# DLRM-style tower: embedding gathers, three Strassen matrix stages, pooling, and top MLP

A Trainium2 kernel in raw Bass, and a series of changes to it. Each change is traced through the code, then its result is given.

Pool gathers embedding rows, the PE and the Vector engine turn them so that features lie on partitions, and three Strassen-Winograd stages, a pooled output stage and a small top MLP follow. In the matrix stages each fp32 operand is split into a high and a low fp32r part in `XO` or `WO`, the Scalar engine writing the high part and the Vector engine the low part, and the PE sums three products per tile into a `PS` bank. A common step number t counts groups of products ("quarters"); the Scalar and Vector loops run over t and place evacuations, operand sums, row turns and register loads at fixed steps. The buffers of `XR` are reused for staging, operands, results and setup scratch. All ordering between engines is by hand-placed semaphore counts such as `x_hi`, `x_lo`, `w_lo`, `quarter`, `turned`, `sums` and `setup_done`.

## The kernel

This version passes the check below. Parts that the changes do not touch are left out, as marked.

~~~python
from contextlib import ExitStack
import concourse.bass as bass
from concourse import mybir
FP32 = mybir.dt.float32
FP32R = mybir.dt.float32r
INT32 = mybir.dt.int32
ALU = mybir.AluOpType
ACT = mybir.ActivationFunctionType
AX = mybir.AxisListType
P = 128
B = 512
F = 8
H = 1024
KT = H // P
Q = 4
QC = H // Q
GROUPS = B // 32
BT = B // P
D1, D2, DENSE = 512, 256, 16
DG = 32
TOP1_PIECES = D1 // P
SLOTS = 8
PAIR_SLOTS = SLOTS - 2
SLOT_BUF = [0, 1, 4, 5, 6, 7, 6, 7]
T0_BUF, T1_BUF = 0, 1
ROW_BUF, SETUP_BUF = 2, 7
V_BUF, Z_BUF, TOP_BUF, LAST_BUF = 4, 5, 6, 7
BN1, BN2, BA1, BO1, BA2, BO2, BT1, BT2, W3 = 0, 8, 16, 24, 32, 40, 48, 52, 54
COLS = 56
C_ROW4, C_ROW, C_FIELD, C_BUF = 0, 8, 16, 24
CONSTS = 32
I_TILE, I_PICK, I_GROUP = 0, BT * F, BT * F + SLOTS
INTS = I_GROUP + GROUPS * F
P1, P2, Q5, Q6, Q7, P4, Q3 = range(7)
ORDER = [(P1, P2, Q5, Q6, Q7, P4, Q3), (P1, P2, Q5, Q3, Q6, Q7, P4), (P1, P2, Q5, Q6, Q7, P4, Q3)]
BANK_A, BANK_B = 4, 0
IDLE_PRODUCTS = 18
def bank_of(m):
    return (m + 4) % 8
STAGE_ENTRY = [0, 7, 14]
STAGE_HALVES = [1, 1, 2]
OZ, Z, TOP = 28, 32, 40
ENTRIES = 42
QUARTERS_OF = [4] * OZ + [8] * (Z - OZ) + [4] * (ENTRIES - Z)
Z_PARTS = [(6, 0, 0), (6, 1, 0), (7, 0, 0), (7, 1, 0), (7, 1, 1), (7, 0, 1), (6, 1, 1), (6, 0, 1)]
KEPT_X = (Z + 4, Z + 5)
def x_slot(e):
    return 4 * (e % 2) if e < Z + 4 else 4 * ((e + 1) % 2)
FIRST = [sum(QUARTERS_OF[:e]) for e in range(ENTRIES + 1)]
QUARTERS = FIRST[ENTRIES]
PIECES = QUARTERS // 2 + 1
DENSE_K = 8 * KT + TOP1_PIECES
def half_batch(i):
    return slice(256 * i, 256 * i + 256)
def stage_of(e):
    return 0 if e < 7 else 1 if e < 14 else 2
def product_of(e):
    s = stage_of(e)
    return ORDER[s][(e - STAGE_ENTRY[s]) // STAGE_HALVES[s]]
def half_of(e):
    s = stage_of(e)
    return (e - STAGE_ENTRY[s]) % STAGE_HALVES[s]
def last_half(e):
    return half_of(e) == STAGE_HALVES[stage_of(e)] - 1
def entry_of(s, j, half=0):
    return STAGE_ENTRY[s] + ORDER[s].index(j) * STAGE_HALVES[s] + half
def matrix_of(e):
    return stage_of(e) + half_of(e)
LOADED = {P1: (0, 0), P2: (1, 0), Q7: (0, 1), Q3: (1, 1)}
ADDED = {Q5: (0, 1), Q6: (1, 1), Q7: (1, 1), P4: (1, 0)}
R_SLOT = 4
R_PIECES = [2 * e + h for s in range(3) for j in ORDER[s] if j in (P2, Q7, Q3) for half in range(STAGE_HALVES[s])
# ... lines 73 to 82 left out
RAW_LOADED, W_SUMMED = {}, {}
# ... lines 84 to 92 left out
def x_done(e, kk):
    return x0_done(1, 2 * e + kk) if e < 2 else 8 + 2 * (e - 2 - sum(e >= i for i in KEPT_X)) + kk + 1
def x0_done(h, pair):
    return 4 * h + pair + 1
KEPT = [{P1: "C11", P2: "C22", Q6: "C12", Q7: "C22"}, {P1: "C11", Q5: "C22", Q6: "C12"},
        {P1: "C11", Q6: "C12", Q7: "C22"}]
COMBINED = [{P2: ("C11", 9, 10), Q7: ("C22", 2, 3), Q3: ("C12", 1, 1)},
            {P2: ("C11", 2, 3), Q6: ("C12", 2, 3), Q7: ("C22", 1, 2)},
            {P2: ("C11", 2, 3), Q7: ("C22", 2, 3), Q3: ("C12", 1, 1)}]
S1, S3, S2, S4 = range(4)
def kept_count(s, j, m):
    return 4 * (sum(len(KEPT[i]) for i in range(s)) + list(KEPT[s]).index(j)) + m + 1
def ev_count(s, which, m):
    return 12 * s + 4 * [c for c, _, _ in COMBINED[s].values()].index(which) + m + 1
def combined_in(t, step):
    found = []
    for e in range(OZ):
        if last_half(e):
            s, j = stage_of(e), product_of(e)
            for m in range(4):
                if j in COMBINED[s] and FIRST[e] + m + COMBINED[s][j][1 + step] == t:
                    found.append((s, j, m))
    return found
SUMS_AT = {
    (0, S1, 0): (4, 5), (0, S2, 0): (7, 8), (0, S3, 0): (11, 12), (0, S4, 0): (14, 15),
    (1, S1, 0): (28, 29), (1, S3, 0): (30, 31), (1, S2, 0): (32, 33), (1, S4, 0): (34, 36),
    (2, S1, 0): (65, 67), (2, S1, 1): (68, 71), (2, S3, 0): (72, 74), (2, S2, 0): (75, 76),
    (2, S3, 1): (76, 77), (2, S2, 1): (79, 80), (2, S4, 0): (81, 82), (2, S4, 1): (83, 84),
}
SUMS = sorted((t, key, i) for key, at in SUMS_AT.items() for i, t in enumerate(at))
SUM_COUNT = {(*key, i): n + 1 for n, (t, key, i) in enumerate(SUMS)}
SPLIT_AT = {1: (2, 3), 2: (2, 3), 13: (2, 3), TOP: (0, 1)}
TURNS_AT = {1: (3, 4), 2: (13, 15, 17, 19), 3: (22, 23, 25, 27), 4: (35, 37, 39, 41),
            5: (55, 56, 59, 60), 6: (95, 99, 103, 107), 7: (111, 112, 117, 119)}
def sum_done(s, which, half, kk):
    return max(SUM_COUNT[s, which, half, i] for i in range(2)) if s == 0 else SUM_COUNT[s, which, half, kk]
def dlrm_tower(nc, table, ints, weights, cols, consts, identity, dense_t, w_dense, out, zero_row):
    table_quarters = table.rearrange("v (q c) -> (v q) c", q=Q)
    with ExitStack() as ctx:
        def sb(name, shape, dt):
            return ctx.enter_context(nc.sbuf_tensor(name, shape, dt))
        def sem(name):
            return ctx.enter_context(nc.semaphore(name))
        XR = sb("XR", [P, 8, KT, B], FP32)
        XO = sb("XO", [P, 8, 2, B], FP32R)
        WO = sb("WO", [P, 2, 2, 1024], FP32R)
        WR = sb("WR", [P, 7, 1024], FP32)
        ident = sb("ident", [P, P], FP32R)
        col = sb("col", [P, COLS], FP32)
        rows0 = sb("rows0", [P, 2, BT], INT32)
        rows = sb("rows", [P, SLOTS - 1, GROUPS], INT32)
        rows_rest = sb("rows_rest", [P, BT, F], INT32)
        tab = sb("tab", [P, 8], INT32)
        inv = sb("inv", [P, 1], FP32)
        wti = sb("wti", [P, 2], FP32)
        final_bias = sb("final_bias", [P, KT], FP32)
        PS = ctx.enter_context(nc.psum_tensor("PS", [P, KT, B], FP32))
        XO_f = XO[:, :, :, :].rearrange("p k s b -> p k s b")
        WO_t = WO[:, :, :, :].rearrange("p r s (m k c) -> p r s m k c", m=2, k=4)
        def flat(buf):
            return XR[:, buf, :, :].rearrange("p k b -> p (k b)")
        setup_f = flat(SETUP_BUF)
        at = [0]
        def scratch(n):
            at[0] += n
            return setup_f[:, at[0] - n:at[0]]
        int_in = scratch(INTS).bitcast(INT32)
# ... lines 160 to 163 left out
        prod_t = scratch(2 * BT * F)
        rows_f = scratch((SLOTS - 1) * GROUPS)
        rows0_f = scratch(2 * BT)
        hot = scratch(SLOTS * F)
        in_pair, rest, is_not, wx, tmp8 = (scratch(F) for _ in range(5))
        both = scratch(2 * PAIR_SLOTS * F)
# ... lines 170 to 175 left out
        cnt = scratch(1)
        prods = scratch((SLOTS - 1) * GROUPS * F)
        def rest_tile(b):
            k = 2 * (b % 2)
            return XR[:, V_BUF + b // 2, k:k + 2, :].rearrange("p k b -> p (k b)")
        Lf = flat(LAST_BUF)
        dense_raw = Lf[0:3 * DG, 0:B + D1]
        dense_x, dense_w = XO[0:3 * DG, KT - 1, 0, :], XO[0:3 * DG, KT - 1, 1, :]
        h2 = [Lf[:, 2 * B + B * k:3 * B + B * k] for k in range(D2 // P)]
        y_sb = Lf[0:1, 4 * B:5 * B]
        ints_in, consts_in, ident_in_done, cols_in, dense_in, out_done = (
            sem(n) for n in ("ints_in", "consts_in", "ident_in", "cols_in", "dense_in", "out_done"))
        chain = sem("chain")
        rows0_ready, rows1_ready, rows2_ready, ident_ready, setup_done = (
            sem(n) for n in ("rows0_ready", "rows1_ready", "rows2_ready", "ident_ready", "setup_done"))
        x0_in = [sem(f"x0_in{b}") for b in range(BT)]
        x0_turned, x0_raw = sem("x0_turned"), sem("x0_raw")
        x1_in = [sem(f"x1_in{b}") for b in range(2)]
        x1_turned, x1_raw = sem("x1_turned"), sem("x1_raw")
        raw_in = [sem(f"raw_in{r}") for r in range(7)]
        w_sum = [sem(f"w_sum{r}") for r in range(7)]
        w_hi, w_lo = sem("w_hi"), sem("w_lo")
        x_hi, x_lo = sem("x_hi"), sem("x_lo")
        quarter = sem("quarter")
        field_in = {(s, h): sem(f"field_in{s}_{h}") for s in range(2, SLOTS) for h in range(2)}
        field1_in = [sem(f"field1_in{i}") for i in range(2)]
        turned = sem("turned")
        t1_sum, t1_copy, sums = sem("t1_sum"), sem("t1_copy"), sem("sums")
        kept, dve_ev, pair_sums = sem("kept"), sem("dve_ev"), sem("pair_sums")
        c_out = {c: sem(f"{c}_out") for c in ("C11", "C12", "C21", "C22")}
        or_out, zr_ready, z_out = sem("or_out"), sem("zr_ready"), sem("z_out")
        rest_in = [sem(f"rest_in{b}") for b in range(BT)]
        z_part, rest_turned, rest_added = sem("z_part"), sem("rest_turned"), sem("rest_added")
        dense_zero, dense_hi, dense_lo = sem("dense_zero"), sem("dense_hi"), sem("dense_lo")
        top1_out, top_hi, top_lo = sem("top1_out"), sem("top_hi"), sem("top_lo")
        top2_done, h2_ready, y_done, y_ready = (sem(n) for n in ("top2_done", "h2_ready", "y_done", "y_ready"))
        def turned_count(slot, h):
            return 2 if slot == 1 else 4 * (slot - 2) + 2 * h + 4
        def staging(slot, h):
            if (slot, h) == (6, 0):
                return flat(3)[:, 0:8 * QC]
            if slot in (6, 7):
                return flat({(6, 1): 4, (7, 0): 5, (7, 1): 4}[slot, h])[:, 8 * QC:16 * QC]
            if slot == 5:
                return flat(2 + h)[:, 0:8 * QC]
            return flat({1: 4, 2: 5, 3: 6, 4: 7}[slot])[:, 8 * QC * h:8 * QC * (h + 1)]
        def z_place(k):
            return (k + 4) % 8
        def source(e, kk, regs):
            k = 2 * kk
            if e < OZ:
# ... lines 227 to 252 left out
        BIAS = [BN1, BN2, BA1]
        FUNC = [ACT.Relu, ACT.Tanh, ACT.Relu]
# ... lines 255 to 257 left out
        def x0_bank(pair):
            return PS[:, pair, :].rearrange("p (k b) -> p k b", k=2)
        def pair_regs(eng, slots):
            return {s: eng.value_load(tab[0:1, s - 2:s - 1], min_val=0, max_val=7) for s in slots}
        def k_half(e, kh):
            return 1 - kh if stage_of(e) == 2 else kh
# ... lines 264 to 276 left out
        def quadrant_rows(block, kh):
            return weights[block:block + 2, :, 512 * kh:512 * (kh + 1)].rearrange("m p c -> p m c")
# ... lines 279 to 323 left out
        def _(pool):
            pool.wait_ge(rows0_ready, 1)
            for b in range(BT):
                pool.indirect_dma_start(flat(ROW_BUF)[:, H * b:H * (b + 1)], None, table,
                                        bass.IndirectOffsetOnAxis(ap=rows0[:, 0, b:b + 1], axis=0))\
                    .then_inc(x0_in[b], 16)
            for b in range(2):
                pool.indirect_dma_start(staging(1, 0)[:, H * b:H * (b + 1)], None, table,
                                        bass.IndirectOffsetOnAxis(ap=rows0[:, 1, b:b + 1], axis=0))\
                    .then_inc(x1_in[b], 16)
            def gather_half(slot, h, groups=range(8)):
                to = staging(slot, h)
                for g in groups:
                    pool.indirect_dma_start(
                        to[:, QC * g:QC * (g + 1)], None, table_quarters,
                        bass.IndirectOffsetOnAxis(ap=rows[:, slot - 1, 8 * h + g:8 * h + g + 1], axis=0),
                    ).then_inc(field_in[slot, h], 16)
            def gather_quarter(i):
                for g in range(4 * i, 4 * i + 4):
                    pool.indirect_dma_start(
                        staging(1, 1)[:, QC * g:QC * (g + 1)], None, table_quarters,
                        bass.IndirectOffsetOnAxis(ap=rows[:, 0, 8 + g:9 + g], axis=0)).then_inc(field1_in[i], 16)
            def add_quadrant(n, split):
                e, h, slot = n // 2, n % 2, raw_slot(n)
                kh, mh = ADDED[product_of(e)]
                kh = k_half(e, kh)
                if n // 2 == entry_of(0, Q6):
                    pool.wait_ge(t1_copy, h + 1)
                elif split is None:
                    pool.wait_ge(raw_in[slot], RAW_LOADED[n])
                else:
                    pool.wait_ge(w_lo, split + 1)
                pool.dma_start(raw_piece(slot), quadrant_rows(8 * matrix_of(e) + 4 * mh + 2 * h, kh),
                               accum_op=ALU.add).then_inc(w_sum[slot], 16)
            def add_piece(s, j, h, half=0):
                e = entry_of(s, j, half)
                before = None if j == Q7 else entry_of(s, {Q5: P1, Q6: Q5, P4: Q6}[j], half)
                add_quadrant(2 * e + h, None if before is None else 2 * before + h)
            pool.wait_ge(rows1_ready, 1)
            for i in range(2):
                gather_quarter(i)
            for h in range(2):
                add_piece(0, Q6, h)
            pool.wait_ge(rows2_ready, 1)
            gather_half(2, 0)
            for h in range(2):
                add_piece(0, Q7, h)
            gather_half(2, 1, range(4))
            for h in range(2):
                add_piece(0, P4, h)
            gather_half(2, 1, range(4, 8))
            gather_half(3, 0)
            gather_half(3, 1)
            pool.wait_ge(setup_done, 1)
            gather_half(4, 0)
            for h in range(2):
# ... lines 380 to 385 left out
            for h in range(2):
                add_piece(1, P4, h)
            pool.wait_ge(sums, sum_done(1, S4, 0, 1))
            pool.wait_ge(x_lo, x_done(entry_of(1, Q7), 1))
            for h in range(2):
                gather_half(5, h)
            for half in range(2):
                for h in range(2):
                    add_piece(2, Q5, h, half)
            pool.wait_ge(turned, turned_count(5, 1))
            gather_half(6, 0)
            for j in (Q6, Q7, P4):
                for half in range(2):
                    for h in range(2):
                        add_piece(2, j, h, half)
            pool.wait_ge(x_lo, x_done(entry_of(2, Q6, 0), 1))
            pool.wait_ge(sums, sum_done(2, S4, 0, 1))
            gather_half(6, 1)
            pool.wait_ge(x_lo, x_done(entry_of(2, Q6, 1), 1))
            pool.wait_ge(sums, sum_done(2, S4, 1, 1))
            gather_half(7, 0)
            pool.wait_ge(turned, turned_count(6, 1))
            gather_half(7, 1)
            pool.wait_ge(x_lo, x_done(entry_of(2, Q3, 1), 1))
            for f in range(F):
                for b in range(BT):
                    if f:
                        pool.wait_ge(rest_in[b], 16 * f)
                    pool.indirect_dma_start(
                        rest_tile(b), None, table,
# ... lines 416 to 420 left out
        def _(act):
# ... lines 422 to 435 left out
            def split_x(e, kk):
                if e in KEPT_X:
                    return
                act.wait_ge(quarter, FIRST[e - 1])
                s1 = x_slot(e) + 2 * kk
                scale = 1.0
                if e < OZ:
                    s, j, half = stage_of(e), product_of(e), half_of(e)
                    if j in (Q5, Q6, Q7, Q3):
                        act.wait_ge(sums, sum_done(s, {Q5: S1, Q6: S2, Q7: S3, Q3: S4}[j], half, kk))
                    elif s == 0:
                        act.wait_ge(x1_raw, x0_done(0, 3))
                        act.wait_ge(turned, turned_count(1, 1))
                    elif s == 1:
                        act.wait_ge(c_out[{P1: "C11", P2: "C12", P4: "C22"}[j]], 2 * kk + 2)
                    else:
                        for c in ("C12", "C22") if j == P1 else ("C11", "C21"):
                            act.wait_ge(c_out[c], 8)
                        act.wait_ge(turned, turned_count((4 if j == P4 else 2) + half, 1))
                    if j in (Q6, Q7):
                        scale = -1.0
                elif e < Z:
                    act.wait_ge(turned, turned_count(6 + (e - OZ) // 2, 1))
                elif e < TOP:
                    matrix, kh, _ = Z_PARTS[e - Z]
                    act.wait_ge(pair_sums if matrix == 6 else or_out, 4 * kh + 2 * kk + 2)
                else:
                    act.wait_ge(rest_added if e == TOP else z_out, 2 * kk + 2)
                nc.scalar.activation(XO[:, s1:s1 + 2, 0, :], source(e, kk, regs), ACT.Copy, scale=scale)\
                    .then_inc(x_hi, 1)
# ... lines 466 to 472 left out
            def evacuate(t):
                e = max(i for i in range(ENTRIES) if FIRST[i] <= t)
                m = t - FIRST[e]
                if e < OZ:
                    s, j = stage_of(e), product_of(e)
                    if not last_half(e):
                        return
                    if j in KEPT[s]:
                        act.wait_ge(quarter, t + 1)
                        if e == 0:
                            act.wait_ge(x0_turned, x0_done(1, 3))
                        elif s == 2 and j == P1:
                            act.wait_ge(turned, turned_count(5, 0))
                        bank = (BANK_B if j in (P2, Q5) else BANK_A) + m
                        nc.scalar.activation(place(s, KEPT[s][j], m), PS[:, bank, :], ACT.Copy).then_inc(kept, 1)
                    elif j == P4:
                        act.wait_ge(quarter, t + 1)
                        if s == 0:
                            act.wait_ge(sums, sum_done(0, S4, 0, 0))
                        if s == 2:
                            act.wait_ge(turned, turned_count(6, 0))
                        nc.scalar.activation(place(s, "C21", m), PS[:, BANK_A + m, :], FUNC[s],
                                             bias=bias_of(s, "C21", m)).then_inc(c_out["C21"], 1)
                elif e == Z - 1:
                    act.wait_ge(quarter, t + 1)
                    if m == 0:
                        act.wait_ge(pair_sums, KT)
                    nc.scalar.activation(XR[:, 3, m, :], PS[:, bank_of(m), :], ACT.Relu,
                                         bias=col[:, BO1 + m:BO1 + m + 1])\
                        .then_inc(or_out, 1)
                elif e == TOP + 1:
                    act.wait_ge(quarter, t + 1)
                    nc.scalar.activation(XR[:, TOP_BUF, m, :], PS[:, bank_of(m), :], ACT.Relu,
                                         bias=col[:, BT1 + m:BT1 + m + 1])\
                        .then_inc(top1_out, 1)
                    act.wait_ge(top1_out, m + 1)
                    nc.scalar.activation(XO[:, 4 + m, 0, :], XR[:, TOP_BUF, m, :], ACT.Copy).then_inc(top_hi, 1)
            split_w(0)
            split_w(1)
# ... lines 512 to 537 left out
            for e in range(ENTRIES):
                n_q = QUARTERS_OF[e]
                split_at = SPLIT_AT.get(e, (1, 2))
                for m in range(n_q):
# ... lines 542 to 555 left out
                            nc.scalar.activation(XR[:, 1, 2 * pair:2 * pair + 2, half_batch(0)], x0_bank(pair),
                                                 ACT.Copy).then_inc(x1_raw, 1)
                    if t:
                        evacuate(t - 1)
                    activate_later(t)
                    if t == 4:
                        for h in range(2):
                            act.wait_ge(t1_sum, h + 1)
                            nc.scalar.activation(WR[:, 2 + h, :], WR[:, h, :], ACT.Copy).then_inc(t1_copy, 1)
                    if t == 24:
                        act.wait_ge(setup_done, 1)
                        regs.update(pair_regs(act, range(2, SLOTS)))
            evacuate(QUARTERS - 1)
            for n in range(D2 // P):
                act.wait_ge(top2_done, n + 1)
                nc.scalar.activation(h2[n], PS[:, n, :], ACT.Relu, bias=col[:, BT2 + n:BT2 + n + 1])\
                    .then_inc(h2_ready, 1)
            act.wait_ge(y_done, 1)
            nc.scalar.activation(y_sb, PS[0:1, 2, :], ACT.Copy).then_inc(y_ready, 1)
        @block.vector
        def _(dve):
            links = [0]
            def link(ins):
                links[0] += 1
                ins.then_inc(chain, 1)
                dve.wait_ge(chain, links[0])
            V_ = nc.vector
            gf = "p (g f) -> p g f"
            sf = "p (s f) -> p s f"
            hot_sf = hot.rearrange(sf, f=F)
            row4_gf = row4.rearrange(gf, f=F)
            row_bf = row_t.rearrange(gf, f=F)
            dve.wait_ge(ints_in, 16)
            dve.wait_ge(consts_in, 16)
            V_.tensor_tensor(hot_sf, int_in[:, I_PICK:I_PICK + SLOTS].unsqueeze(2).broadcast_to([P, SLOTS, F]),
                             cst[:, C_FIELD:C_FIELD + F].unsqueeze(1).broadcast_to([P, SLOTS, F]), ALU.is_equal)
            link(V_.tensor_tensor(row_bf, int_in[:, I_TILE:I_TILE + BT * F].rearrange(gf, f=F),
                                  cst[:, C_ROW:C_ROW + F].unsqueeze(1).broadcast_to([P, BT, F]), ALU.add))
            for s in range(2):
                last = V_.tensor_tensor(prod_t[:, BT * F * s:BT * F * (s + 1)].rearrange(gf, f=F), row_bf,
                                        hot_sf[:, s, :].unsqueeze(1).broadcast_to([P, BT, F]), ALU.mult)
            link(last)
            link(V_.tensor_reduce(rows0_f, prod_t.rearrange(gf, f=F), AX.X, ALU.add))
            V_.tensor_copy(rows0[:, :, :].rearrange("p s b -> p (s b)"), rows0_f).then_inc(rows0_ready, 1)
            link(V_.scalar_tensor_tensor(out=row4_gf, in0=int_in[:, I_GROUP:I_GROUP + GROUPS * F].rearrange(gf, f=F),
                                         scalar=float(Q), in1=cst[:, C_ROW4:C_ROW4 + F].unsqueeze(1)
                                         .broadcast_to([P, GROUPS, F]), op0=ALU.mult, op1=ALU.add))
            def slot_rows(first, n):
# ... lines 604 to 610 left out
                return V_.tensor_copy(rows[:, first - 1:first - 1 + n, :].rearrange("p s g -> p (s g)"), rows_f[:, a:b])
            slot_rows(1, 1).then_inc(rows1_ready, 1)
            dve.wait_ge(ident_in_done, 16)
            V_.tensor_copy(ident[:, :], ident_in).then_inc(ident_ready, 1)
            def split_w(n):
                dve.wait_ge(w_hi, n + 1)
                V_.tensor_tensor(WO[:, n % 2, 1, :], WR[:, raw_slot(n), :], WO[:, n % 2, 0, :].bitcast(FP32),
                                 ALU.subtract).then_inc(w_lo, 1)
            def x0_lo(h, pair):
                dve.wait_ge(x_hi, x0_done(h, pair))
                k = slice(2 * pair, 2 * pair + 2)
                V_.tensor_tensor(XO[:, k, 1, half_batch(h)], x0_bank(pair),
                                 XO[:, k, 0, half_batch(h)].bitcast(FP32), ALU.subtract).then_inc(x_lo, 1)
            split_w(0)
            split_w(1)
            slot_rows(2, 6).then_inc(rows2_ready, 1)
            for h in range(2):
                x0_lo(h, 0)
                x0_lo(h, 1)
                if h:
                    for i in range(2):
                        dve.wait_ge(raw_in[2 + i], 16)
                        V_.tensor_tensor(WR[:, i, :], WR[:, i, :], WR[:, 2 + i, :], ALU.add).then_inc(t1_sum, 1)
                x0_lo(h, 2)
                x0_lo(h, 3)
            def setup_rest():
                V_.tensor_reduce(in_pair, hot[:, 2 * F:].rearrange("p (s f) -> p f s", f=F), AX.X, ALU.max)
                link(V_.tensor_tensor(is_not, hot[:, 0:F], hot[:, F:2 * F], ALU.max))
                V_.tensor_scalar(wx, is_not, -1.0, 1.0, ALU.mult, ALU.add)
                link(V_.tensor_scalar(rest, in_pair, -1.0, 1.0, ALU.mult, ALU.add))
                V_.tensor_reduce(cnt, rest, AX.X, ALU.add)
                link(V_.tensor_tensor(wx, wx, rest, ALU.mult))
                V_.scalar_tensor_tensor(out=prod_t[:, 0:BT * F].rearrange(gf, f=F), in0=row_bf, scalar=-float(zero_row),
                                        in1=wx.unsqueeze(1).broadcast_to([P, BT, F]), op0=ALU.add, op1=ALU.mult)
                link(V_.tensor_scalar(cnt, cnt, 1.0, float(PAIR_SLOTS // 2), ALU.mult, ALU.add))
                V_.tensor_scalar(rows_rest[:, :, :], prod_t[:, 0:BT * F].rearrange(gf, f=F), 1.0, float(zero_row), ALU.mult, ALU.add)
                V_.reciprocal(inv[:, :], cnt)
                for j in range(2):
                    V_.tensor_tensor(both[:, j * PAIR_SLOTS * F:(j + 1) * PAIR_SLOTS * F].rearrange(sf, f=F),
                                     hot_sf[:, 2:, :], hot_sf[:, j, :].unsqueeze(1).broadcast_to([P, PAIR_SLOTS, F]),
                                     ALU.mult)
                    V_.tensor_tensor(wt_prod[:, j * F:(j + 1) * F], hot_sf[:, j, :], rest, ALU.mult)
                V_.tensor_copy(buf_f, cst[:, C_BUF:C_BUF + PAIR_SLOTS])
                link(V_.tensor_tensor(tmp8, hot_sf[:, 0, :], hot_sf[:, 1, :], ALU.mult))
                V_.tensor_reduce(sel, both.rearrange("p (n f) -> p n f", f=F), AX.X, ALU.add)
                V_.tensor_reduce(wt, wt_prod.rearrange("p (n f) -> p n f", f=F), AX.X, ALU.add)
                link(V_.tensor_reduce(same, tmp8, AX.X, ALU.add))
                for j, t_buf in enumerate((T0_BUF, T1_BUF)):
                    link(V_.tensor_scalar(buf_d, buf_f, -1.0, float(t_buf), ALU.mult, ALU.add))
                    link(V_.tensor_tensor(buf_d, buf_d, sel[:, j * PAIR_SLOTS:(j + 1) * PAIR_SLOTS], ALU.mult))
                    if j == 0:
                        V_.tensor_scalar(same, same, -1.0, 1.0, ALU.mult, ALU.add)
                    else:
                        V_.tensor_tensor(wt[:, 0:1], wt[:, 0:1], same, ALU.mult)
                    link(V_.tensor_tensor(buf_f, buf_f, buf_d, ALU.add))
                V_.tensor_copy(tab[:, 0:PAIR_SLOTS], buf_f)
                V_.tensor_scalar(wti[:, :], wt, inv[:, 0:1], None, ALU.mult)
                dve.wait_ge(cols_in, 16)
                link(V_.scalar_tensor_tensor(out=final_bias[:, :], in0=col[:, BA2:BA2 + KT], scalar=2.0,
                                             in1=col[:, BO2:BO2 + KT], op0=ALU.mult, op1=ALU.add))
                V_.tensor_scalar(final_bias[:, :], final_bias[:, :], inv[:, 0:1], None, ALU.mult).then_inc(setup_done, 1)
            def split_x(e, kk):
                if e in KEPT_X:
                    return
                s1 = x_slot(e) + 2 * kk
                dve.wait_ge(x_hi, x_done(e, kk))
                hi, lo = XO[:, s1:s1 + 2, 0, :].bitcast(FP32), XO[:, s1:s1 + 2, 1, :]
                if e < OZ and product_of(e) in (Q6, Q7):
                    V_.scalar_tensor_tensor(out=lo, in0=source(e, kk, regs), scalar=-1.0, in1=hi, op0=ALU.mult,
                                            op1=ALU.subtract).then_inc(x_lo, 1)
                else:
                    V_.tensor_tensor(lo, source(e, kk, regs), hi, ALU.subtract).then_inc(x_lo, 1)
            def turn(slot, i):
                if slot == 1:
                    dve.wait_ge(field1_in[i], 16 * 4)
                    i += 2
                else:
                    dve.wait_ge(field_in[slot, i // 2], 16 * 8)
                h, b = i // 2, 128 * i
                if i == 0 and slot == 2:
# ... lines 691 to 695 left out
                V_.transpose(XR[:, SLOT_BUF[slot], :, b:b + 128].rearrange("p k (g b) -> p g k b", b=32),
                             staging(slot, h)[:, 1024 * (i % 2):1024 * (i % 2 + 1)]
                             .rearrange("p (g h k) -> p g k h", g=4, k=KT)).then_inc(turned, 1)
            def of_slot(slot, k):
                return XR[:, bass.ds(regs[slot], 1), k:k + 2, :].rearrange("p o k b -> p (o k) b")
            def operand_sum(s, which, half, i):
                def made(w, part):
                    dve.wait_ge(sums, SUM_COUNT[s, w, half, part])
                if s == 0:
                    sl = slice(256 * i, 256 * i + 256)
                    a11, a12, a21, a22 = (XR[:, b, k:k + 4, sl] for b in (0, 1) for k in (0, 4))
                    s1, s3, s2, s4 = XR[:, 2, 4:8, sl], a21, XR[:, 3, 0:4, sl], a12
                    if which == S1:
                        if i == 0:
                            dve.wait_ge(x1_raw, x0_done(0, 3))
                        else:
                            dve.wait_ge(turned, turned_count(1, 1))
                    elif which == S3:
                        dve.wait_ge(x0_raw, x0_done(i, 1))
                    elif which == S4:
                        dve.wait_ge(x0_raw, x0_done(i, 3))
                else:
                    k = 2 * i
                    lo, hi = slice(k, k + 2), slice(4 + k, 6 + k)
                    if s == 1:
                        a11, a12, a21, a22 = XR[:, 2, lo, :], XR[:, 2, hi, :], XR[:, 3, lo, :], XR[:, 3, hi, :]
                        s1, s3, s2, s4 = XR[:, 1, lo, :], a21, a11, a12
                        for c in {S1: ("C21", "C22"), S3: ("C11",), S4: ("C12",)}.get(which, ()):
                            dve.wait_ge(c_out[c], 2 * i + 2)
                    else:
                        a11, a12, a21, a22 = (of_slot(slot + half, k0) for slot in (2, 4) for k0 in (4 + k, k))
                        s1, s3 = XR[:, 2 + half, hi, :], XR[:, 6 + half, hi, :]
                        s2, s4 = XR[:, 4 + half, hi, :], XR[:, 4 + half, lo, :]
                        if which == S1:
                            for c in ("C11", "C12", "C21", "C22"):
                                dve.wait_ge(c_out[c], 8)
                            dve.wait_ge(turned, turned_count(4 + half, 1))
                if which == S3:
                    made(S1, i)
                    out, one, two = s3, a21, a11
                elif which == S2:
                    made(S1 if s == 0 else S3, i)
                    out, one, two = s2, a11, s1
                elif which == S4:
                    made(S2, i)
                    out, one, two = s4, a12, s2
                else:
                    out, one, two = s1, a21, a22
                V_.tensor_tensor(out, one, two, ALU.subtract).then_inc(sums, 1)
# ... lines 745 to 765 left out
            def evacuate(t):
                e = max(i for i in range(ENTRIES) if FIRST[i] <= t)
                m = t - FIRST[e]
                if e < OZ:
                    return
                if e in (Z + 3, TOP - 1):
                    dve.wait_ge(quarter, t + 1)
                    k = m
                    if e == TOP - 1:
                        k = 4 + m
                        dve.wait_ge(rest_added, k + 1)
                    V_.scalar_tensor_tensor(out=XR[:, Z_BUF, z_place(k), :], in0=PS[:, bank_of(k), :], scalar=inv[:, 0:1],
                                            in1=XR[:, 0, k, :], op0=ALU.mult, op1=ALU.add)\
                        .then_inc(z_part if e == Z + 3 else z_out, 1)
                elif e == TOP + 1:
                    dve.wait_ge(top_hi, m + 1)
                    V_.tensor_tensor(XO[:, 4 + m, 1, :], XR[:, TOP_BUF, m, :], XO[:, 4 + m, 0, :].bitcast(FP32),
                                     ALU.subtract).then_inc(top_lo, 1)
            def add_rest(k):
                dve.wait_ge(rest_turned, k + 1)
                to = XR[:, Z_BUF, z_place(k), :] if k < 4 else XR[:, 0, k, :]
                if k < 4:
                    dve.wait_ge(z_part, k + 1)
                V_.scalar_tensor_tensor(out=to, in0=PS[:, bank_of(k % 4), :], scalar=inv[:, 0:1], in1=to,
                                        op0=ALU.mult, op1=ALU.add).then_inc(rest_added, 1)
            def pair_sum(t):
                e = max(i for i in range(ENTRIES) if FIRST[i] <= t)
                m = t - FIRST[e]
                if e >= OZ or stage_of(e) != 2 or not last_half(e) or product_of(e) not in (P4, Q3):
                    return
                c, other = ("C11", "C21") if product_of(e) == P4 else ("C12", "C22")
                for which in (c, other):
                    dve.wait_ge(c_out[which], 8 + m + 1)
                V_.tensor_tensor(place(2, c, m), place(2, c, m), place(2, other, m), ALU.add).then_inc(pair_sums, 1)
            regs = {}
            for e in range(ENTRIES):
                split_at = SPLIT_AT.get(e, (1, 2))
                for m in range(QUARTERS_OF[e]):
# ... lines 804 to 811 left out
                        evacuate(t - 1)
                    combine(t)
                    if t and t % 2 == 0:
                        split_w(t // 2 + 1)
                    for kk in range(2):
                        if m == split_at[kk] and 2 <= e + 1 < ENTRIES:
                            split_x(e + 1, kk)
                    if t >= 2:
                        pair_sum(t - 2)
                    if t == 12:
                        setup_rest()
                    for slot, at in TURNS_AT.items():
                        for i in range(len(at)):
                            if at[i] == t:
                                turn(slot, i)
                    for at, key, i in SUMS:
                        if at == t:
                            operand_sum(*key, i)
                    if t == 24:
                        dve.wait_ge(setup_done, 1)
                        regs.update(pair_regs(dve, range(2, SLOTS)))
                    if e in (TOP - 2, TOP - 1):
                        add_rest(4 * (e - TOP + 2) + m)
                    if FIRST[Z] <= t < FIRST[Z] + 8:
                        k = t - FIRST[Z]
                        if k == 0:
                            dve.wait_ge(x_lo, x_done(Z - 1, 1))
                            V_.memset(dense_raw, 0.0).then_inc(dense_zero, 1)
                        V_.tensor_scalar(XR[:, 0, k, :], XR[:, 0, k, :], wti[:, 0:1], final_bias[:, k:k + 1],
                                         ALU.mult, ALU.add).then_inc(zr_ready, 1)
# ... lines 842 to 844 left out
            evacuate(QUARTERS - 1)
        @block.tensor
        def _(pe):
            def product(bank, slot, i, x0, first, last, before_k=None, cols=slice(0, B)):
                for k in range(4):
                    if before_k is not None:
                        before_k(k)
                    for n, (ws, xs) in enumerate(((0, 0), (0, 1), (1, 0))):
                        mm = nc.tensor.matmul(PS[:, bank, cols], WO_t[:, slot, ws, i, k, :], XO[:, x0 + k, xs, cols],
                                              start=first and k == 0 and n == 0, stop=last and k == 3 and n == 2,
                                              skip_group_check=True)
                return mm
            def dense_part(m):
                if m == 0:
                    pe.wait_ge(dense_lo, 2)
                return nc.tensor.matmul(PS[:, bank_of(m), :], dense_w[:, P * m:P * (m + 1)], dense_x,
                                        start=False, stop=True, skip_group_check=True)
            def entry(e, first, last, bank_free, and_then=None, mh=0):
                for m in range(QUARTERS_OF[e]):
                    t = FIRST[e] + m
                    if t % 2 == 0:
                        pe.wait_ge(w_lo, t // 2 + 1)
                    if first:
                        bank_free(m)
                    mm = product(bank_of(4 * mh + m), t // 2 % 2, t % 2, x_slot(e), first, last,
                                 (lambda k: k % 2 or pe.wait_ge(x_lo, x_done(e, k // 2))) if m == 0 else None)
                    if and_then is not None:
                        mm = and_then(m)
                    mm.then_inc(quarter, 1)
            pe.wait_ge(ident_ready, 1)
            def turn_rows(rows_, b, k):
                tile = rows_[:, H * b:H * (b + 1)].rearrange("p (c k) -> p k c", k=KT)
                at = 256 * (k % 2) + P * (b % 2)
                return nc.tensor.transpose(PS[:, k // 2, at:at + P], tile[:, k, :], ident[:, :].bitcast(FP32))
            def keep_running(n):
                for _ in range(n):
                    nc.tensor.matmul(PS[:, KT - 1, 0:P], ident[:, :], ident[:, :], start=True, stop=True)
            keep_running(IDLE_PRODUCTS)
            for b in range(2):
                pe.wait_ge(x0_in[b], 16)
                for k in range(4):
                    turn = turn_rows(flat(ROW_BUF), b, k)
                    if b and k % 2:
                        turn.then_inc(x0_turned, 1)
                keep_running(2)
            for k in range(4, KT):
                for b in range(2):
                    turn = turn_rows(flat(ROW_BUF), b, k)
                if k % 2:
                    turn.then_inc(x0_turned, 1)
            keep_running(2)
            def turn_second_half(first):
                for k in range(first, first + 4):
                    if k % 2 == 0:
                        pe.wait_ge(x0_raw, x0_done(0, k // 2))
                    for b in range(2, BT):
                        pe.wait_ge(x0_in[b], 16)
                        turn = turn_rows(flat(ROW_BUF), b, k)
                    if k % 2:
                        turn.then_inc(x0_turned, 1)
            def turn_second_field(first):
                for k in range(first, first + 4):
                    if k % 2 == 0:
                        pe.wait_ge(x0_raw, x0_done(1, k // 2))
                    for b in range(2):
                        pe.wait_ge(x1_in[b], 16)
                        turn = turn_rows(staging(1, 0), b, k)
                    if k % 2:
# ... lines 913 to 973 left out
            def no_wait(m):
                pass
# ... lines 976 to 984 left out
            for e in range(Z, TOP):
# ... lines 986 to 996 left out
                entry(e, e in (Z, Z + 4), e in (Z + 3, TOP - 1), lambda m, mh=mh: pe.wait_ge(or_out, 4 * mh + m + 1),
                      None, mh)
            entry(TOP, True, False, lambda m: pe.wait_ge(rest_added, 4 + m + 1))
            entry(TOP + 1, False, False, no_wait, dense_part)
            last = PIECES - 1
# ... lines 1002 to 1016 left out
def kernel(**inputs):
# ... lines 1018 to 1023 left out
    zero_row = int(starts[-1])
    def cut(w, m_tiles=KT):
        return w.reshape(P, KT, P, m_tiles).transpose(3, 0, 1, 2).reshape(m_tiles, P, KT * P)
    wa1, wo1 = a["L0_rec_Wa1"], a["L0_rec_Wo1"]
# ... lines 1028 to 1042 left out
    arrays = {
        "table": np.concatenate([*tables, np.zeros((1, H), np.float32)]),
        "ints": np.concatenate([by_tile, np.broadcast_to(picks, (P, SLOTS)), np.tile(by_group, (Q, 1))], axis=1),
# ... lines 1046 to 1054 left out
    for name, x in arrays.items():
        arrays[name] = x = np.ascontiguousarray(x)
        args.append(nc.dram_tensor(name, x.shape, mybir.dt.from_np(x.dtype), kind="ExternalInput").ap())
    out = nc.dram_tensor("out", (B, 1), FP32, kind="ExternalOutput").ap()
# ... lines 1059 to 1062 left out
~~~

## The check

Each version is built for the chip and then run in the instruction-level simulator with its race detector on. The run must end, and the outputs must be finite and agree with the reference within bounds. A version can fail by a data race (a PSUM bank conflict among them), a semaphore race, a deadlock, NaN or inf, wrong values, a read of memory that it has not written, or a refusal by the build. The simulator fills memory that was never written with NaN and refuses most reads of bytes that still belong to an earlier tile.

## Change 1, to the kernel above

~~~diff
--- before.py
+++ after.py
@@ -34,7 +34,7 @@
 P1, P2, Q5, Q6, Q7, P4, Q3 = range(7)
 ORDER = [(P1, P2, Q5, Q6, Q7, P4, Q3), (P1, P2, Q5, Q3, Q6, Q7, P4), (P1, P2, Q5, Q6, Q7, P4, Q3)]
 BANK_A, BANK_B = 4, 0
-IDLE_PRODUCTS = 18
+IDLE_PRODUCTS, IDLE_BETWEEN = 36, 4
 def bank_of(m):
     return (m + 4) % 8
 STAGE_ENTRY = [0, 7, 14]
@@ -147,6 +147,7 @@
         wti = sb("wti", [P, 2], FP32)
         final_bias = sb("final_bias", [P, KT], FP32)
         PS = ctx.enter_context(nc.psum_tensor("PS", [P, KT, B], FP32))
+        idle = XO[:, KT - 1, 1, 256:]
         XO_f = XO[:, :, :, :].rearrange("p k s b -> p k s b")
         WO_t = WO[:, :, :, :].rearrange("p r s (m k c) -> p r s m k c", m=2, k=4)
         def flat(buf):
@@ -186,8 +187,8 @@
         ints_in, consts_in, ident_in_done, cols_in, dense_in, out_done = (
             sem(n) for n in ("ints_in", "consts_in", "ident_in", "cols_in", "dense_in", "out_done"))
         chain = sem("chain")
-        rows0_ready, rows1_ready, rows2_ready, ident_ready, setup_done = (
-            sem(n) for n in ("rows0_ready", "rows1_ready", "rows2_ready", "ident_ready", "setup_done"))
+        idle_ready, rows0_ready, rows1_ready, rows2_ready, ident_ready, setup_done = (
+            sem(n) for n in ("idle_ready", "rows0_ready", "rows1_ready", "rows2_ready", "ident_ready", "setup_done"))
         x0_in = [sem(f"x0_in{b}") for b in range(BT)]
         x0_turned, x0_raw = sem("x0_turned"), sem("x0_raw")
         x1_in = [sem(f"x1_in{b}") for b in range(2)]
@@ -585,6 +586,7 @@
             hot_sf = hot.rearrange(sf, f=F)
             row4_gf = row4.rearrange(gf, f=F)
             row_bf = row_t.rearrange(gf, f=F)
+            V_.memset(idle.bitcast(FP32), 0.0).then_inc(idle_ready, 1)
             dve.wait_ge(ints_in, 16)
             dve.wait_ge(consts_in, 16)
             V_.tensor_tensor(hot_sf, int_in[:, I_PICK:I_PICK + SLOTS].unsqueeze(2).broadcast_to([P, SLOTS, F]),
@@ -871,28 +873,29 @@
                     if and_then is not None:
                         mm = and_then(m)
                     mm.then_inc(quarter, 1)
-            pe.wait_ge(ident_ready, 1)
             def turn_rows(rows_, b, k):
                 tile = rows_[:, H * b:H * (b + 1)].rearrange("p (c k) -> p k c", k=KT)
                 at = 256 * (k % 2) + P * (b % 2)
                 return nc.tensor.transpose(PS[:, k // 2, at:at + P], tile[:, k, :], ident[:, :].bitcast(FP32))
             def keep_running(n):
                 for _ in range(n):
-                    nc.tensor.matmul(PS[:, KT - 1, 0:P], ident[:, :], ident[:, :], start=True, stop=True)
+                    nc.tensor.matmul(PS[:, KT - 1, 0:256], idle[:, 0:P], idle, start=True, stop=True)
+            pe.wait_ge(idle_ready, 1)
             keep_running(IDLE_PRODUCTS)
+            pe.wait_ge(ident_ready, 1)
             for b in range(2):
                 pe.wait_ge(x0_in[b], 16)
                 for k in range(4):
                     turn = turn_rows(flat(ROW_BUF), b, k)
                     if b and k % 2:
                         turn.then_inc(x0_turned, 1)
-                keep_running(2)
+                keep_running(IDLE_BETWEEN if b == 0 else 1)
             for k in range(4, KT):
                 for b in range(2):
                     turn = turn_rows(flat(ROW_BUF), b, k)
                 if k % 2:
                     turn.then_inc(x0_turned, 1)
-            keep_running(2)
+            keep_running(1)
             def turn_second_half(first):
                 for k in range(first, first + 4):
                     if k % 2 == 0:
~~~

The change feeds the PE's idle products from `idle`, a zeroed slice of `XO` announced by `idle_ready`, widens their output to 256 columns, alters their counts and moves the `ident_ready` wait behind the first batch. Two things are to be checked: whether every idle read of that slice ends before `x0_lo` overwrites it, and whether `PS[:, KT - 1, 0:256]` holds no needed value while idle products write it.

`idle` is plane 7, low half, columns 256 to 511. The memset fills all of it, and the PE waits for `idle_ready` before its 36 + 4 + 1 + 1 = 42 idle products. `x0_lo(h, pair)` writes at `half_batch(h)`, so h = 0 stays in columns 0 to 255 and only `x0_lo(1, 3)` overlaps. Its one wait is `x_hi` at `x0_done(1, 3)` = 8, and it reads second-half transposes in bank 3. The kernel above passes with that wait, so count 8 carries their completion. They come from `turn_second_half`, defined after the last `keep_running(1)`, and the Trainium skill's TensorE page says MATMULs complete in program order. Every idle read has then ended.

`KT - 1` is bank 7, while `turn_rows` writes `PS[:, k // 2, at:at + P]`, banks 0 to 3. Bank 7 is first needed as `BANK_A + 3` of entry 0, behind all `keep_running` calls. The kernel above leaves identity products in that bank and still passes, so entry 0 overwrites what it finds there; zeros would do no harm even if they were added to, so the idle products displace nothing. `ident_ready` is still awaited before the first `turn_rows`.

Verdict: it passes the check.

Result: the version passed the check.

## Change 2, on top of change 1

~~~diff
--- before.py
+++ after.py
@@ -50,6 +50,7 @@
 QUARTERS = FIRST[ENTRIES]
 PIECES = QUARTERS // 2 + 1
 DENSE_K = 8 * KT + TOP1_PIECES
+IN_FLIGHT = 2
 def half_batch(i):
     return slice(256 * i, 256 * i + 256)
 def stage_of(e):
@@ -114,7 +115,7 @@
                     found.append((s, j, m))
     return found
 SUMS_AT = {
-    (0, S1, 0): (4, 5), (0, S2, 0): (7, 8), (0, S3, 0): (11, 12), (0, S4, 0): (14, 15),
+    (0, S1, 0): (4, 5), (0, S2, 0): (7, 8), (0, S3, 0): (11, 12), (0, S4, 0): (15, 17),
     (1, S1, 0): (28, 29), (1, S3, 0): (30, 31), (1, S2, 0): (32, 33), (1, S4, 0): (34, 36),
     (2, S1, 0): (65, 67), (2, S1, 1): (68, 71), (2, S3, 0): (72, 74), (2, S2, 0): (75, 76),
     (2, S3, 1): (76, 77), (2, S2, 1): (79, 80), (2, S4, 0): (81, 82), (2, S4, 1): (83, 84),
@@ -122,8 +123,9 @@
 SUMS = sorted((t, key, i) for key, at in SUMS_AT.items() for i, t in enumerate(at))
 SUM_COUNT = {(*key, i): n + 1 for n, (t, key, i) in enumerate(SUMS)}
 SPLIT_AT = {1: (2, 3), 2: (2, 3), 13: (2, 3), TOP: (0, 1)}
-TURNS_AT = {1: (3, 4), 2: (13, 15, 17, 19), 3: (22, 23, 25, 27), 4: (35, 37, 39, 41),
+TURNS_AT = {1: (3, 4), 2: (19, 21, 23, 24), 3: (27, 31, 35, 39), 4: (40, 41, 43, 44),
             5: (55, 56, 59, 60), 6: (95, 99, 103, 107), 7: (111, 112, 117, 119)}
+REGS_AT = {45: (2, 3), 47: (4, 5), 51: (6, 7)}
 def sum_done(s, which, half, kk):
     return max(SUM_COUNT[s, which, half, i] for i in range(2)) if s == 0 else SUM_COUNT[s, which, half, kk]
 def dlrm_tower(nc, table, ints, weights, cols, consts, identity, dense_t, w_dense, out, zero_row):
@@ -335,12 +337,16 @@
             def gather_half(slot, h, groups=range(8)):
                 to = staging(slot, h)
                 for g in groups:
+                    if g >= IN_FLIGHT:
+                        pool.wait_ge(field_in[slot, h], 16 * (g - IN_FLIGHT + 1))
                     pool.indirect_dma_start(
                         to[:, QC * g:QC * (g + 1)], None, table_quarters,
                         bass.IndirectOffsetOnAxis(ap=rows[:, slot - 1, 8 * h + g:8 * h + g + 1], axis=0),
                     ).then_inc(field_in[slot, h], 16)
             def gather_quarter(i):
                 for g in range(4 * i, 4 * i + 4):
+                    if g % 4 >= IN_FLIGHT:
+                        pool.wait_ge(field1_in[i], 16 * (g % 4 - IN_FLIGHT + 1))
                     pool.indirect_dma_start(
                         staging(1, 1)[:, QC * g:QC * (g + 1)], None, table_quarters,
                         bass.IndirectOffsetOnAxis(ap=rows[:, 0, 8 + g:9 + g], axis=0)).then_inc(field1_in[i], 16)
@@ -563,9 +569,9 @@
                         for h in range(2):
                             act.wait_ge(t1_sum, h + 1)
                             nc.scalar.activation(WR[:, 2 + h, :], WR[:, h, :], ACT.Copy).then_inc(t1_copy, 1)
-                    if t == 24:
+                    if t in REGS_AT:
                         act.wait_ge(setup_done, 1)
-                        regs.update(pair_regs(act, range(2, SLOTS)))
+                        regs.update(pair_regs(act, REGS_AT[t]))
             evacuate(QUARTERS - 1)
             for n in range(D2 // P):
                 act.wait_ge(top2_done, n + 1)
@@ -635,7 +641,7 @@
                         V_.tensor_tensor(WR[:, i, :], WR[:, i, :], WR[:, 2 + i, :], ALU.add).then_inc(t1_sum, 1)
                 x0_lo(h, 2)
                 x0_lo(h, 3)
-            def setup_rest():
+            def rest_setup():
                 V_.tensor_reduce(in_pair, hot[:, 2 * F:].rearrange("p (s f) -> p f s", f=F), AX.X, ALU.max)
                 link(V_.tensor_tensor(is_not, hot[:, 0:F], hot[:, F:2 * F], ALU.max))
                 V_.tensor_scalar(wx, is_not, -1.0, 1.0, ALU.mult, ALU.add)
@@ -647,6 +653,7 @@
                 link(V_.tensor_scalar(cnt, cnt, 1.0, float(PAIR_SLOTS // 2), ALU.mult, ALU.add))
                 V_.tensor_scalar(rows_rest[:, :, :], prod_t[:, 0:BT * F].rearrange(gf, f=F), 1.0, float(zero_row), ALU.mult, ALU.add)
                 V_.reciprocal(inv[:, :], cnt)
+            def pair_setup():
                 for j in range(2):
                     V_.tensor_tensor(both[:, j * PAIR_SLOTS * F:(j + 1) * PAIR_SLOTS * F].rearrange(sf, f=F),
                                      hot_sf[:, 2:, :], hot_sf[:, j, :].unsqueeze(1).broadcast_to([P, PAIR_SLOTS, F]),
@@ -820,8 +827,6 @@
                             split_x(e + 1, kk)
                     if t >= 2:
                         pair_sum(t - 2)
-                    if t == 12:
-                        setup_rest()
                     for slot, at in TURNS_AT.items():
                         for i in range(len(at)):
                             if at[i] == t:
@@ -829,9 +834,13 @@
                     for at, key, i in SUMS:
                         if at == t:
                             operand_sum(*key, i)
-                    if t == 24:
+                    if t == 9:
+                        rest_setup()
+                    elif t == 16:
+                        pair_setup()
+                    if t in REGS_AT:
                         dve.wait_ge(setup_done, 1)
-                        regs.update(pair_regs(dve, range(2, SLOTS)))
+                        regs.update(pair_regs(dve, REGS_AT[t]))
                     if e in (TOP - 2, TOP - 1):
                         add_rest(4 * (e - TOP + 2) + m)
                     if FIRST[Z] <= t < FIRST[Z] + 8:
~~~

The change makes Pool wait on `field_in` and `field1_in` between row gathers, divides `setup_rest` in two, and moves several turns, sums and register loads to other steps. Two things are to be checked: whether each partial-count wait on those semaphores has a determined meaning with two gathers outstanding, and whether `regs` holds each slot on both engines before `source` or `of_slot` uses it.

`gather_quarter(0)` issues g = 0 and g = 1 with no wait between them, and each adds 16 to `field1_in[0]`. At g = 2 Pool waits for `16 * (g % 4 - IN_FLIGHT + 1)` = 16 while the two can still be outstanding and the count can reach 32. The Trainium skill's DMA page says that the 16 engines finish independently and that two DMAs in flight on one semaphore can fill each other's count. Sixteen may be gather 0 alone or a mixture of both, so the wait identifies neither. `gather_half` has the same fault on `field_in`, but Pool reaches it only after both quarters.

The loads into `regs` stand at steps 45, 47 and 51 on both engines. The Vector loop first splits a stage-2 entry, 14, at steps 54 and 55, and `of_slot` starts at step 65, so that place holds.

The partial waits only throttle: the gathers fill disjoint `QC` slices and `turn` waits for the full `16 * 4`. A chip would lose no data, yet the check's rule against a semaphore race is broken at the first such wait.

Verdict: it fails with a semaphore race.

Result: the version failed with a semaphore race.

~~~text
SemaphoreRace: Pool (I-235) waits for semaphore $154 field1_in0 >= 16, which can be met by Pool (I-229) (incremented it to 16) and also by Pool (I-232) (incremented it to 32): on hardware the wait may pass after either.
~~~

## Change 3, on top of change 1

~~~diff
--- before.py
+++ after.py
@@ -34,7 +34,7 @@
 P1, P2, Q5, Q6, Q7, P4, Q3 = range(7)
 ORDER = [(P1, P2, Q5, Q6, Q7, P4, Q3), (P1, P2, Q5, Q3, Q6, Q7, P4), (P1, P2, Q5, Q6, Q7, P4, Q3)]
 BANK_A, BANK_B = 4, 0
-IDLE_PRODUCTS, IDLE_BETWEEN = 36, 4
+IDLE_PRODUCTS, IDLE_BETWEEN = 44, 8
 def bank_of(m):
     return (m + 4) % 8
 STAGE_ENTRY = [0, 7, 14]
@@ -124,6 +124,7 @@
 SPLIT_AT = {1: (2, 3), 2: (2, 3), 13: (2, 3), TOP: (0, 1)}
 TURNS_AT = {1: (3, 4), 2: (13, 15, 17, 19), 3: (22, 23, 25, 27), 4: (35, 37, 39, 41),
             5: (55, 56, 59, 60), 6: (95, 99, 103, 107), 7: (111, 112, 117, 119)}
+REGS_AT = {38: (2, 3), 40: (4, 5), 42: (6, 7)}
 def sum_done(s, which, half, kk):
     return max(SUM_COUNT[s, which, half, i] for i in range(2)) if s == 0 else SUM_COUNT[s, which, half, kk]
 def dlrm_tower(nc, table, ints, weights, cols, consts, identity, dense_t, w_dense, out, zero_row):
@@ -147,7 +148,7 @@
         wti = sb("wti", [P, 2], FP32)
         final_bias = sb("final_bias", [P, KT], FP32)
         PS = ctx.enter_context(nc.psum_tensor("PS", [P, KT, B], FP32))
-        idle = XO[:, KT - 1, 1, 256:]
+        idle = XO[:, KT - 1, 1, 256:256 + P]
         XO_f = XO[:, :, :, :].rearrange("p k s b -> p k s b")
         WO_t = WO[:, :, :, :].rearrange("p r s (m k c) -> p r s m k c", m=2, k=4)
         def flat(buf):
@@ -635,7 +636,7 @@
                         V_.tensor_tensor(WR[:, i, :], WR[:, i, :], WR[:, 2 + i, :], ALU.add).then_inc(t1_sum, 1)
                 x0_lo(h, 2)
                 x0_lo(h, 3)
-            def setup_rest():
+            def rest_setup():
                 V_.tensor_reduce(in_pair, hot[:, 2 * F:].rearrange("p (s f) -> p f s", f=F), AX.X, ALU.max)
                 link(V_.tensor_tensor(is_not, hot[:, 0:F], hot[:, F:2 * F], ALU.max))
                 V_.tensor_scalar(wx, is_not, -1.0, 1.0, ALU.mult, ALU.add)
@@ -647,6 +648,7 @@
                 link(V_.tensor_scalar(cnt, cnt, 1.0, float(PAIR_SLOTS // 2), ALU.mult, ALU.add))
                 V_.tensor_scalar(rows_rest[:, :, :], prod_t[:, 0:BT * F].rearrange(gf, f=F), 1.0, float(zero_row), ALU.mult, ALU.add)
                 V_.reciprocal(inv[:, :], cnt)
+            def pair_setup():
                 for j in range(2):
                     V_.tensor_tensor(both[:, j * PAIR_SLOTS * F:(j + 1) * PAIR_SLOTS * F].rearrange(sf, f=F),
                                      hot_sf[:, 2:, :], hot_sf[:, j, :].unsqueeze(1).broadcast_to([P, PAIR_SLOTS, F]),
@@ -820,8 +822,6 @@
                             split_x(e + 1, kk)
                     if t >= 2:
                         pair_sum(t - 2)
-                    if t == 12:
-                        setup_rest()
                     for slot, at in TURNS_AT.items():
                         for i in range(len(at)):
                             if at[i] == t:
@@ -829,9 +829,13 @@
                     for at, key, i in SUMS:
                         if at == t:
                             operand_sum(*key, i)
-                    if t == 24:
+                    if t == 9:
+                        rest_setup()
+                    elif t == 12:
+                        pair_setup()
+                    if t in REGS_AT:
                         dve.wait_ge(setup_done, 1)
-                        regs.update(pair_regs(dve, range(2, SLOTS)))
+                        regs.update(pair_regs(dve, REGS_AT[t]))
                     if e in (TOP - 2, TOP - 1):
                         add_rest(4 * (e - TOP + 2) + m)
                     if FIRST[Z] <= t < FIRST[Z] + 8:
@@ -879,7 +883,7 @@
                 return nc.tensor.transpose(PS[:, k // 2, at:at + P], tile[:, k, :], ident[:, :].bitcast(FP32))
             def keep_running(n):
                 for _ in range(n):
-                    nc.tensor.matmul(PS[:, KT - 1, 0:256], idle[:, 0:P], idle, start=True, stop=True)
+                    nc.tensor.matmul(PS[:, KT - 1, 0:P], idle, idle, start=True, stop=True)
             pe.wait_ge(idle_ready, 1)
             keep_running(IDLE_PRODUCTS)
             pe.wait_ge(ident_ready, 1)
@@ -889,13 +893,13 @@
                     turn = turn_rows(flat(ROW_BUF), b, k)
                     if b and k % 2:
                         turn.then_inc(x0_turned, 1)
-                keep_running(IDLE_BETWEEN if b == 0 else 1)
+                keep_running(IDLE_BETWEEN if b == 0 else 2)
             for k in range(4, KT):
                 for b in range(2):
                     turn = turn_rows(flat(ROW_BUF), b, k)
                 if k % 2:
                     turn.then_inc(x0_turned, 1)
-            keep_running(1)
+            keep_running(2)
             def turn_second_half(first):
                 for k in range(first, first + 4):
                     if k % 2 == 0:
~~~

The change narrows `idle` to 128 columns, runs more idle products, divides `setup_rest` into `rest_setup` and `pair_setup`, and spreads the Vector engine's register loads over steps 38 to 42. Two things are to be checked: whether the Vector engine's `regs` holds each slot before `of_slot` or `source` reads it, and whether all idle reads finish before `x0_lo` writes the `idle` columns.

`REGS_AT` loads slots 2 and 3 at step 38, 4 and 5 at 40, 6 and 7 at 42, each behind `dve.wait_ge(setup_done, 1)`. The last instruction of `pair_setup` makes that increment at step 12, and `rest_setup`, which prepares `rest` and `inv` for it, stands at step 9. The first `of_slot` call is sum `(2, S1, 0)` at step 65. Stage 1 splits wait on `c_out` or `sums`, results in fixed buffers. Stage 2 opens with entry 14, split while e = 13: `FIRST[13]` = 52 and `SPLIT_AT` (2, 3) give steps 54 and 55. All six slots are loaded by then.

`idle` is plane 7, columns 256 to 383, zeroed whole before `idle_ready`. 44 + 8 + 2 + 2 = 56 products read it. `x0_lo(0, 3)` writes columns 0 to 255 only; `x0_lo(1, 3)` overlaps and waits for `x_hi` = 8. It reads second-half transposes under that single wait in the passing version it starts from, so count 8 follows them. They stand behind the last `keep_running(2)`, and PE products complete in program order, so all 56 reads are over.

Verdict: it passes the check.

Result: the version passed the check.

## Change 4, on top of change 3

~~~diff
--- before.py
+++ after.py
@@ -34,7 +34,7 @@
 P1, P2, Q5, Q6, Q7, P4, Q3 = range(7)
 ORDER = [(P1, P2, Q5, Q6, Q7, P4, Q3), (P1, P2, Q5, Q3, Q6, Q7, P4), (P1, P2, Q5, Q6, Q7, P4, Q3)]
 BANK_A, BANK_B = 4, 0
-IDLE_PRODUCTS, IDLE_BETWEEN = 44, 8
+IDLE_PRODUCTS, IDLE_BETWEEN = 36, 4
 def bank_of(m):
     return (m + 4) % 8
 STAGE_ENTRY = [0, 7, 14]
@@ -114,7 +114,7 @@
                     found.append((s, j, m))
     return found
 SUMS_AT = {
-    (0, S1, 0): (4, 5), (0, S2, 0): (7, 8), (0, S3, 0): (11, 12), (0, S4, 0): (14, 15),
+    (0, S1, 0): (4, 5), (0, S2, 0): (7, 8), (0, S3, 0): (11, 12), (0, S4, 0): (15, 17),
     (1, S1, 0): (28, 29), (1, S3, 0): (30, 31), (1, S2, 0): (32, 33), (1, S4, 0): (34, 36),
     (2, S1, 0): (65, 67), (2, S1, 1): (68, 71), (2, S3, 0): (72, 74), (2, S2, 0): (75, 76),
     (2, S3, 1): (76, 77), (2, S2, 1): (79, 80), (2, S4, 0): (81, 82), (2, S4, 1): (83, 84),
@@ -122,9 +122,9 @@
 SUMS = sorted((t, key, i) for key, at in SUMS_AT.items() for i, t in enumerate(at))
 SUM_COUNT = {(*key, i): n + 1 for n, (t, key, i) in enumerate(SUMS)}
 SPLIT_AT = {1: (2, 3), 2: (2, 3), 13: (2, 3), TOP: (0, 1)}
-TURNS_AT = {1: (3, 4), 2: (13, 15, 17, 19), 3: (22, 23, 25, 27), 4: (35, 37, 39, 41),
+TURNS_AT = {1: (3, 4), 2: (19, 21, 23, 24), 3: (27, 31, 35, 39), 4: (40, 41, 43, 44),
             5: (55, 56, 59, 60), 6: (95, 99, 103, 107), 7: (111, 112, 117, 119)}
-REGS_AT = {38: (2, 3), 40: (4, 5), 42: (6, 7)}
+REGS_AT = {45: (2, 3), 47: (4, 5), 51: (6, 7)}
 def sum_done(s, which, half, kk):
     return max(SUM_COUNT[s, which, half, i] for i in range(2)) if s == 0 else SUM_COUNT[s, which, half, kk]
 def dlrm_tower(nc, table, ints, weights, cols, consts, identity, dense_t, w_dense, out, zero_row):
@@ -148,7 +148,7 @@
         wti = sb("wti", [P, 2], FP32)
         final_bias = sb("final_bias", [P, KT], FP32)
         PS = ctx.enter_context(nc.psum_tensor("PS", [P, KT, B], FP32))
-        idle = XO[:, KT - 1, 1, 256:256 + P]
+        idle = XO[:, KT - 1, 1, 256:]
         XO_f = XO[:, :, :, :].rearrange("p k s b -> p k s b")
         WO_t = WO[:, :, :, :].rearrange("p r s (m k c) -> p r s m k c", m=2, k=4)
         def flat(buf):
@@ -363,6 +363,8 @@
                 add_quadrant(2 * e + h, None if before is None else 2 * before + h)
             pool.wait_ge(rows1_ready, 1)
             for i in range(2):
+                for ready, count in ((x1_in[0], 16), (x1_in[1], 16)) if i == 0 else ((field1_in[0], 16 * 4),):
+                    pool.wait_ge(ready, count)
                 gather_quarter(i)
             for h in range(2):
                 add_piece(0, Q6, h)
@@ -564,9 +566,9 @@
                         for h in range(2):
                             act.wait_ge(t1_sum, h + 1)
                             nc.scalar.activation(WR[:, 2 + h, :], WR[:, h, :], ACT.Copy).then_inc(t1_copy, 1)
-                    if t == 24:
+                    if t in REGS_AT:
                         act.wait_ge(setup_done, 1)
-                        regs.update(pair_regs(act, range(2, SLOTS)))
+                        regs.update(pair_regs(act, REGS_AT[t]))
             evacuate(QUARTERS - 1)
             for n in range(D2 // P):
                 act.wait_ge(top2_done, n + 1)
@@ -831,7 +833,7 @@
                             operand_sum(*key, i)
                     if t == 9:
                         rest_setup()
-                    elif t == 12:
+                    elif t == 16:
                         pair_setup()
                     if t in REGS_AT:
                         dve.wait_ge(setup_done, 1)
@@ -877,29 +879,28 @@
                     if and_then is not None:
                         mm = and_then(m)
                     mm.then_inc(quarter, 1)
+            pe.wait_ge(ident_ready, 1)
             def turn_rows(rows_, b, k):
                 tile = rows_[:, H * b:H * (b + 1)].rearrange("p (c k) -> p k c", k=KT)
                 at = 256 * (k % 2) + P * (b % 2)
                 return nc.tensor.transpose(PS[:, k // 2, at:at + P], tile[:, k, :], ident[:, :].bitcast(FP32))
             def keep_running(n):
                 for _ in range(n):
-                    nc.tensor.matmul(PS[:, KT - 1, 0:P], idle, idle, start=True, stop=True)
-            pe.wait_ge(idle_ready, 1)
+                    nc.tensor.matmul(PS[:, KT - 1, 0:P], ident[:, :], ident[:, :], start=True, stop=True)
             keep_running(IDLE_PRODUCTS)
-            pe.wait_ge(ident_ready, 1)
             for b in range(2):
                 pe.wait_ge(x0_in[b], 16)
                 for k in range(4):
                     turn = turn_rows(flat(ROW_BUF), b, k)
                     if b and k % 2:
                         turn.then_inc(x0_turned, 1)
-                keep_running(IDLE_BETWEEN if b == 0 else 2)
+                keep_running(IDLE_BETWEEN if b == 0 else 1)
             for k in range(4, KT):
                 for b in range(2):
                     turn = turn_rows(flat(ROW_BUF), b, k)
                 if k % 2:
                     turn.then_inc(x0_turned, 1)
-            keep_running(2)
+            keep_running(1)
             def turn_second_half(first):
                 for k in range(first, first + 4):
                     if k % 2 == 0:
~~~

The change returns the idle products to `ident`, leaves the `idle` memset without a waiter, adds Pool waits before `gather_quarter`, and moves turns, sums, `pair_setup` and register loads to later steps. Two things are to be checked: whether the `idle` memset is ordered before `x0_lo` writes the same part of `XO`, and whether every moved step still precedes its consumers without a circular wait.

The memset is the first Vector instruction and covers plane 7, columns 256 to 511. No product reads `idle` any longer. `x0_lo(1, 3)` writes that part later on the same in-order queue, with many operations and `chain` waits between. Between these two writes the Vector engine waits on `chain` for Vector instructions issued after the memset, so the zeros land first. An unawaited `idle_ready` blocks nothing, and `ident_ready` precedes every read of `ident`.

Pool's new waits take full counts of gathers already issued: 16 on each `x1_in`, 64 on `field1_in[0]`. Through step 16 the Vector engine splits pieces up to 9, the stage-0 Q7 pair, whose adds Pool issues before waiting for `setup_done`. Pool's P4 adds need `w_lo` 7 and 8, made at steps 10 and 12. `pair_setup` at 16 therefore depends on nothing behind it.

The S4 sums at 15 and 17 precede the Q3 split, entry 6, at 21 and 22. Turns of slots 2 to 4 end at 44 and loads at 51, while `split_at` places entry 14 at 54 and 55.

Verdict: it passes the check.

Result: the version passed the check.

## Change 5, on top of change 3

~~~diff
--- before.py
+++ after.py
@@ -148,7 +148,7 @@
         wti = sb("wti", [P, 2], FP32)
         final_bias = sb("final_bias", [P, KT], FP32)
         PS = ctx.enter_context(nc.psum_tensor("PS", [P, KT, B], FP32))
-        idle = XO[:, KT - 1, 1, 256:256 + P]
+        idle = XO[:, KT - 1, 1, 0:P]
         XO_f = XO[:, :, :, :].rearrange("p k s b -> p k s b")
         WO_t = WO[:, :, :, :].rearrange("p r s (m k c) -> p r s m k c", m=2, k=4)
         def flat(buf):
@@ -564,9 +564,9 @@
                         for h in range(2):
                             act.wait_ge(t1_sum, h + 1)
                             nc.scalar.activation(WR[:, 2 + h, :], WR[:, h, :], ACT.Copy).then_inc(t1_copy, 1)
-                    if t == 24:
+                    if t in REGS_AT:
                         act.wait_ge(setup_done, 1)
-                        regs.update(pair_regs(act, range(2, SLOTS)))
+                        regs.update(pair_regs(act, REGS_AT[t]))
             evacuate(QUARTERS - 1)
             for n in range(D2 // P):
                 act.wait_ge(top2_done, n + 1)
~~~

The change moves `idle` from columns 256 onward to columns 0 to 127 of the same `XO` plane, and makes the Scalar engine load its registers at the `REGS_AT` steps instead of step 24. Two things are to be checked: whether the Scalar engine's `regs` holds each slot before `split_x` passes it to `source`, and whether every `keep_running` read of `idle` is ordered before `x0_lo` writes those columns.

The Scalar engine now loads slots 2 and 3 at step 38, 4 and 5 at 40, 6 and 7 at 42, after `setup_done`, which `pair_setup` raises at step 12. In `split_x`, stage-0 and stage-1 entries wait on `x1_raw`, `turned`, `sums` or `c_out`; slot operands begin with entry 14. `SPLIT_AT[13]` = (2, 3) puts that entry's splits at steps 54 and 55, so this place holds.

`idle` is now plane 7, columns 0 to 127. `x0_lo(0, 3)` writes planes 6 and 7 of the low half at `half_batch(0)`, columns 0 to 255, and covers all of it. Its wait is `x_hi` at `x0_done(0, 3)` = 4, the fourth pair of the first half. That pair needs only first-half transposes, and the fourth `x0_turned` increment sits on the k = 7, b = 1 transpose. The closing `keep_running(2)` comes after it and increments nothing, so two reads of `idle` can still be running when the Vector engine writes.

The write races with those reads. Their products go to bank 7 and are discarded, so a chip's numbers would not change; the detector's rule is broken.

Verdict: it fails with a data race.

Result: the version failed with a data race.

~~~text
RaceCondition: Single-core race (core 0)
WRITE(XO) without proper synchronization with prior op READ(XO) which is PE instruction #72, but this WRITE is only synchronized with PE instructions through #70.
Prior Instruction I-2806 :  PE Matmult out=[dt.float32@PS_set+3584:[[4096, 128], [1, 128]]] in=[dt.float32r@XO_set+7680:[[8192, 128], [1, 128]], dt.float32r@XO_set+7680:[[8192, 128], [1, 128]]] start_tensor_calc=True stop_tensor_calc=True tile_size=(128, 128) tile_position=(0, 0) 
Current Instruction I-1771 : DVE TensorTensor wait:S[x_hi]>=4 out=[dt.float32r@XO_set+6656:[[8192, 128], [1024, 2], [1, 256]]] in=[dt.float32@PS_set+1536:[[4096, 128], [1, 512]], dt.float32@XO_set+6144:[[8192, 128], [1024, 2], [1, 256]]] op=AluOpType.subtract  update:S[x_lo]++1
~~~

## Change 6, to the kernel above

~~~diff
--- before.py
+++ after.py
@@ -871,7 +871,6 @@
                     if and_then is not None:
                         mm = and_then(m)
                     mm.then_inc(quarter, 1)
-            pe.wait_ge(ident_ready, 1)
             def turn_rows(rows_, b, k):
                 tile = rows_[:, H * b:H * (b + 1)].rearrange("p (c k) -> p k c", k=KT)
                 at = 256 * (k % 2) + P * (b % 2)
~~~

The change removes the PE's wait on `ident_ready`, which stood ahead of the idle products and the first transposes. Two things are to be checked: whether the Vector engine's copy into `ident` is complete before `keep_running(IDLE_PRODUCTS)` reads it, and whether the PE's wait on `x0_in` orders that copy before `turn_rows` uses `ident`.

`ident` is written once in the printed code, by `V_.tensor_copy(ident[:, :], ident_in)`, which increments `ident_ready`. That copy stands behind the Vector engine's waits on `ints_in` and `consts_in`, several `link` waits on `chain`, `slot_rows(1, 1)` and the wait on `ident_in_done`. On the PE, with the wait gone, the first instructions are the 18 products of `keep_running(IDLE_PRODUCTS)`, and each takes `ident[:, :]` as both operands. No semaphore stands ahead of them, so the PE reads `ident` while the Vector engine is still waiting for its input transfers. The tile has never been written at that point.

`x0_in[0]` counts a Pool gather that waits only for `rows0_ready`. The Vector engine raises `rows0_ready` on its copy into `rows0`, which it issues before the copy into `ident`. Reaching 16 on `x0_in` therefore says nothing of `ident`, and `turn_rows` is unordered against the copy as well; on a chip those transposes could use a stale matrix. The idle products come first in PE order, so the unwritten read is met there.

Verdict: it reads memory that it has not written, or goes out of bounds.

Result: the version read memory that it had not written, or went out of bounds.

~~~text
RuntimeError: Attempt to read data for sbuf tensor ident (id: 10) accessed memory that's uninitialized
~~~
